# A change to a kernel

A Trainium2 kernel in Tile. Each change is traced through the code before it is run; then its result is given, and at the end why.

## The inputs

From the reference program:

~~~python
kernel_name = 'mk_xattn_ffn_d1_seqx_r4_8e2e26'
~~~

The reference program's inputs, by name, type and shape:

~~~text
x: float32 [4, 512, 256]
ctx_768: float32 [4, 512, 192]
L0_xattn_Wq: float32 [256, 256]
L0_xattn_bq: float32 [256]
L0_xattn_Wk: float32 [192, 256]
L0_xattn_bk: float32 [256]
L0_xattn_Wv: float32 [192, 256]
L0_xattn_bv: float32 [256]
L0_ffn_Wr: float32 [8, 256]
L0_ffn_W1: float32 [8, 1024, 256]
L0_ffn_b1: float32 [8, 1024]
L0_ffn_W2: float32 [8, 256, 1024]
L0_ffn_b2: float32 [8, 256]
~~~

## The kernel

This version passes the check below.

~~~python
from contextlib import ExitStack
import numpy as np
import concourse.bass as bass
import concourse.tile as tile
from concourse import mybir
from concourse.bass import ds
from concourse.masks import make_identity
from concourse._compat import with_exitstack
F32 = mybir.dt.float32
F32R = mybir.dt.float32r
F16 = mybir.dt.float16
I32 = mybir.dt.int32
AF = mybir.ActivationFunctionType
ALU = mybir.AluOpType
AX = mybir.AxisListType
P = 128
NB, S, D, C = 4, 512, 256, 192
H = 256
E, M = 8, 1024
NTOK = NB * S
EPS = 1e-5
NOV = 4
MAXOV = 32
ROW = D + E
RSQRT_MAGIC = float(0x5F3759DF)
EARLY = (0, 1)
OROW_POOL = (0, 1)
OBLK_POOL = ()
NOH = 8
NRING = 15
HOT = 100
VL_POOL = False
@with_exitstack
def tile_xattn_moe(ctx: ExitStack, tc: tile.TileContext, x, ctx_t, w_q, w_v,
                   w1, b1, w2, b2, out):
    nc = tc.nc
    sync, act, dve, pool, pe = nc.sync, nc.scalar, nc.vector, nc.gpsimd, nc.tensor
    const = ctx.enter_context(tc.tile_pool(name="const", bufs=1))
    ring = ctx.enter_context(tc.tile_pool(name="ring", bufs=NRING))
    sm = ctx.enter_context(tc.tile_pool(name="sm", bufs=3))
    wraw = ctx.enter_context(tc.tile_pool(name="wraw", bufs=3))
    wsp = [ctx.enter_context(tc.tile_pool(name="wspa", bufs=8)), None]
    ffn = ctx.enter_context(tc.tile_pool(name="ffn", bufs=2))
    dram = ctx.enter_context(tc.tile_pool(name="dram", bufs=1, space=bass.MemoryType.DRAM))
    ps = ctx.enter_context(tc.tile_pool(name="ps", bufs=2, space=bass.MemoryType.PSUM))
    ps1 = ctx.enter_context(tc.tile_pool(name="ps1", bufs=1, space=bass.MemoryType.PSUM))
    attn = ExitStack()
    ab = attn.enter_context(tc.tile_pool(name="ab", bufs=2))
    ab1 = attn.enter_context(tc.tile_pool(name="ab1", bufs=1))
    def f32(ap):
        return ap.bitcast(F32)
    def mm_hl(o, pairs):
        n = len(pairs)
        for i, (l, r) in enumerate(pairs):
            pe.matmul(o, l, r, start=(i == 0), stop=(i == n - 1))
    def t2k(name, dt=F32R):
        return ring.tile([P, 512], dt, name=name, tag="t2k")
    xts, crs = {}, {}
    def load_x(b):
        xts[b] = ab.tile([P, 4, D], F32, name=f"xt{b}", tag="xt", bufs=4)
        for h in range(2) if b == 0 else (slice(0, 4),):
            ts_ = slice(2 * h, 2 * h + 2) if b == 0 else h
            sync.dma_start(xts[b][:, ts_, :], x[b, :, ts_, :])
    def load_c(b):
        cr = wraw.tile([P, 1024], F32, name=f"cr{b}", tag="raw")
        sync.dma_start(cr, ctx_t[b])
        crs[b] = cr
    load_x(0)
    wq_all = const.tile([P, 2 * D + 2 * (C + 1) + 2 + 2 * E], F32, name="wq_all")
    sync.dma_start(wq_all, w_q)
    o = 2 * D
    wq_sb = wq_all[:, 0:o].rearrange("p (k i) -> p k i", k=2)
    ka_sb = wq_all[:, o:o + 2 * (C + 1)].rearrange("p (k i) -> p k i", k=2)
    o += 2 * (C + 1)
    bq_sb = wq_all[:, o:o + 2]
    wr_sb = wq_all[:, o + 2:o + 2 + 2 * E].rearrange("p (k e) -> p k e", k=2)
    load_c(0)
    stv = wraw.tile([P, 1024], F32, name="stv", tag="raw")
    wv1, wv2, wvb = stv[:, 0:H], stv[:, H:2 * H], stv[:, 2 * H:3 * H]
    sync.dma_start(stv[:, 0:3 * H], w_v)
    for b in range(1, NB):
        load_x(b)
    b1_sb = const.tile([P, E, 8], F32, name="b1_sb")
    sync.dma_start(b1_sb, b1.rearrange("e p m -> p e m"))
    ident = const.tile([P, P], F32, name="ident")
    make_identity(nc, ident)
    iota_c = const.tile([P, P], F32, name="iota_c")
    pool.iota(iota_c, [[1, P]], base=0, channel_multiplier=0, allow_small_or_imprecise_dtypes=True)
    iota_p = const.tile([P, 1], F32, name="iota_p")
    pool.iota(iota_p, [[0, 1]], base=0, channel_multiplier=1, allow_small_or_imprecise_dtypes=True)
    tokid = const.tile([P, 16], F32, name="tokid")
    pool.iota(tokid, [[P, 16]], base=1, channel_multiplier=1, allow_small_or_imprecise_dtypes=True)
    bh = const.tile([P, 2, C + 1], F32R, name="bh")
    bl = const.tile([P, 2, C + 1], F32R, name="bl")
    tb = const.tile([P, 2], F32, name="tb")
    v1h = const.tile([P, H], F32R, name="v1h")
    v1l = const.tile([P, H], F32R, name="v1l")
    v4 = const.tile([P, H], F32R, name="v4")
    v5 = const.tile([P, H], F32R, name="v5")
    SC = 1.0 / 16.0
    def setup_b():
        for i in range(2):
            pb = ps.tile([P, 512], F32, name=f"pb{i}", tag="C")
            for k in range(2):
                pe.matmul(pb[:, 0:C + 1], wq_sb[:, k, i * P:(i + 1) * P], ka_sb[:, k, :],
                          start=(k == 0), stop=(k == 1))
            act.mul(bh[:, i, :], pb[:, 0:C + 1], SC)
            dve.scalar_tensor_tensor(bl[:, i, :], pb[:, 0:C + 1], SC, f32(bh[:, i, :]), op0=ALU.mult, op1=ALU.subtract)
        pbb = ps.tile([P, 512], F32, name="pbb", tag="C")
        for k in range(2):
            pe.matmul(pbb[:, 0:1], ka_sb[:, k, 0:P], bq_sb[:, k:k + 1], start=(k == 0), stop=(k == 1))
        for k in range(2):
            pe.matmul(pbb[0:65, 1:2], ka_sb[:, k, P:C + 1], bq_sb[:, k:k + 1], start=(k == 0), stop=(k == 1))
        dve.tensor_scalar(tb[:, 0:1], pbb[:, 0:1], SC, None, op0=ALU.mult)
        dve.tensor_scalar(tb[0:65, 1:2], pbb[0:65, 1:2], SC, None, op0=ALU.mult)
    def setup_v():
        act.copy(v1h, wv1)
        pool.tensor_tensor(v1l, wv1, f32(v1h), op=ALU.subtract)
        act.copy(v4, wv2)
        act.copy(v5[0:64], wv2[0:64])
        pool.tensor_tensor(v4[64:128], wv2[64:128], f32(v4[64:128]), op=ALU.subtract)
        pool.memset(f32(v5[64:128]), 0.0)
        act.copy(v5[64:65], wvb[64:65])
        wvh = stv[:, 3 * H:4 * H].bitcast(F32R)
        act.copy(wvh[96:97], wvb[96:97])
        pool.tensor_tensor(v5[96:97], wvb[96:97], f32(wvh[96:97]), op=ALU.subtract)
    c5s, q5s = [], []
    for i in range(2):
        q5 = const.tile([P, S], F32R, name=f"q5_{i}")
        pool.memset(f32(q5[64:128]), 0.0)
        q5s.append(q5)
        c5 = const.tile([P, S], F32R, name=f"c5_{i}")
        pool.memset(f32(c5[64:128]), 0.0)
        pool.memset(f32(c5[64:65]), 1.0)
        pool.memset(f32(c5[96:97]), 1.0)
        c5s.append(c5)
    def rstd_of(var, n):
        v = sm.tile([P, n], F32, name=f"rs_v{n}")
        dve.tensor_scalar(v, var, EPS, None, op0=ALU.add)
        it = sm.tile([P, n], I32, name=f"rs_i{n}")
        dve.tensor_scalar(it, v.bitcast(I32), 1, None, op0=ALU.logical_shift_right)
        y = sm.tile([P, n], F32, name=f"rs_y{n}")
        dve.tensor_scalar(y.bitcast(I32), it, -1.0, RSQRT_MAGIC, op0=ALU.mult, op1=ALU.add)
        for _ in range(3):
            t = sm.tile([P, n], F32, name=f"rs_t{n}")
            dve.scalar_tensor_tensor(t, v, -0.5, y, op0=ALU.mult, op1=ALU.mult)
            u = sm.tile([P, n], F32, name=f"rs_u{n}")
            dve.tensor_tensor(u, t, y, op=ALU.mult)
            y2 = sm.tile([P, n], F32, name=f"rs_y{n}")
            dve.scalar_tensor_tensor(y2, u, 1.5, y, op0=ALU.add, op1=ALU.mult)
            y = y2
        return y
    def ln_stats(mv, t, src):
        st = sm.tile([P, 6], F32, name="ln_st")
        dve.bn_stats(st, src)
        dve.bn_aggr(mv[:, t, :], st)
    def ln_scale(mv, n, pl, nm):
        r0 = rstd_of(mv[:, :, 1], n)
        r = pl.tile([P, n], F32, name=f"{nm}_r")
        dve.tensor_copy(r, r0)
        nmr = pl.tile([P, n], F32, name=f"{nm}_m")
        dve.scalar_tensor_tensor(nmr, mv[:, :, 0], -1.0, r, op0=ALU.mult, op1=ALU.mult)
        return r, nmr
    def ln_apply(eng, dst, src, r, nmr, i):
        if eng is act:
            act.activation(dst, src, AF.Identity, bias=nmr[:, i:i + 1], scale=r[:, i:i + 1])
        else:
            eng.tensor_scalar(dst, src, r[:, i:i + 1], nmr[:, i:i + 1], op0=ALU.mult, op1=ALU.add)
    ln1 = {}
    def ln1_stats(bs, nm):
        mv = const.tile([P, 4 * len(bs), 2], F32, name=f"ln1mv{nm}")
        for i, b in enumerate(bs):
            for t in range(4):
                ln_stats(mv, 4 * i + t, xts[b][:, t, :])
        r, nmr = ln_scale(mv, 4 * len(bs), const, f"ln1{nm}")
        for i, b in enumerate(bs):
            ln1[b] = (r, nmr, 4 * i)
    bt = {b: {} for b in range(NB)}
    def prep_norm(b):
        xn = ab1.tile([P, 4, D], F32, name="xn")
        r, nmr, o = ln1[b]
        for t in range(4):
            ln_apply(dve if b == 0 and t % 2 else act, xn[:, t, :], xts[b][:, t, :], r, nmr, o + t)
        bt[b]["xn"] = xn
    def prep_c(b):
        cr = crs[b]
        c1, c2 = cr[:, 0:S], cr[:, S:2 * S]
        c1h = ab.tile([P, S], F32R, name="c1h")
        c1l = ab.tile([P, S], F32R, name="c1l")
        c4 = ab.tile([P, S], F32R, name="c4")
        c5 = c5s[b % 2]
        act.copy(c1h, c1)
        pool.tensor_tensor(c1l, c1, f32(c1h), op=ALU.subtract)
        act.copy(c4, c2)
        pool.tensor_tensor(c5[0:64], c2[0:64], f32(c4[0:64]), op=ALU.subtract)
        bt[b]["c"] = (c1h, c1l, c4, c5)
    def prep_xT(b):
        xn = bt[b]["xn"]
        xh = ab1.tile([P, 2, S], F32R, name="xh")
        xl = ab1.tile([P, 2, S], F32R, name="xl")
        for k in range(2):
            pt = ps.tile([P, 512], F32, name="pt", tag="B")
            for t in range(4):
                pe.transpose(pt[:, t * P:(t + 1) * P], xn[:, t, k * P:(k + 1) * P], ident)
            act.copy(xh[:, k, :], pt)
            dve.tensor_tensor(xl[:, k, :], pt, f32(xh[:, k, :]), op=ALU.subtract)
        bt[b]["xT"] = (xh, xl)
    def prep_v(b, gs=(0, 1)):
        c1h, c1l, c4, c5 = bt[b]["c"]
        bt[b].setdefault("v", [])
        for g in gs:
            vh, vl = t2k("vh"), t2k("vl")
            pv = ps.tile([P, 512], F32, name="pv", tag="A", bufs=3)
            for j in range(2):
                kt = slice((2 * g + j) * P, (2 * g + j + 1) * P)
                mm_hl(pv[:, j * H:(j + 1) * H],
                      [(c1h[:, kt], v1h), (c1l[:, kt], v1h), (c1h[:, kt], v1l), (c4[:, kt], v4),
                       (c5[0:97, kt], v5[0:97])])
            act.copy(vh, pv)
            if VL_POOL:
                vf = ab.tile([P, S], F32, name="vf")
                act.copy(vf, pv)
                pool.tensor_tensor(vl, vf, f32(vh), op=ALU.subtract)
            else:
                dve.tensor_tensor(vl, pv, f32(vh), op=ALU.subtract)
            for j in range(2):
                bt[b]["v"].append((vh[:, j * H:(j + 1) * H], vl[:, j * H:(j + 1) * H]))
    def prep_qa(b):
        xh, xl = bt[b]["xT"]
        q1h, q1l = t2k("q1h"), t2k("q1l")
        prs = [(bh, xh), (bl, xh), (bh, xl)]
        pa = ps.tile([P, 512], F32, name="pa", tag="A", bufs=3)
        mm_hl(pa, [(l[:, k, 0:P], r[:, k, :]) for k in range(2) for l, r in prs])
        act.activation(q1h, pa, AF.Identity, bias=tb[:, 0:1])
        dve.scalar_tensor_tensor(q1l, pa, tb[:, 0:1], f32(q1h), op0=ALU.add, op1=ALU.subtract)
        bt[b]["q"] = (q1h, q1l)
    def prep_qc(b):
        xh, xl = bt[b]["xT"]
        prs = [(bh, xh), (bl, xh), (bh, xl)]
        q4, q5 = t2k("q4"), q5s[b % 2]
        pc = ps.tile([P, 512], F32, name="pc", tag="A", bufs=3)
        mm_hl(pc[0:65], [(l[:, k, P:C + 1], r[:, k, :]) for k in range(2) for l, r in prs])
        act.activation(q5[0:65], pc[0:65], AF.Identity, bias=tb[0:65, 1:2])
        dve.scalar_tensor_tensor(q4[64:128], pc[0:64], tb[0:64, 1:2], f32(q5[0:64]), op0=ALU.add, op1=ALU.subtract)
        act.activation(q4[0:64], pc[0:64], AF.Identity, bias=tb[0:64, 1:2])
        dve.scalar_tensor_tensor(q5[96:97], pc[64:65], tb[64:65, 1:2], f32(q5[64:65]), op0=ALU.add, op1=ALU.subtract)
        bt[b]["q"] += (q4, q5)
    at = {}
    units = [(b, 0, 4) for b in range(NB - 1)] + [(NB - 1, 0, 2), (NB - 1, 2, 2)]
    unit_of = {(u[0], t): u for u in units for t in range(u[1], u[1] + u[2])}
    un = {u: {} for u in units}
    def scores(b, t):
        q1h, q1l, q4, q5 = bt[b]["q"]
        c1h, c1l, c4, c5 = bt[b]["c"]
        q = slice(t * P, (t + 1) * P)
        pss = ps.tile([P, 512], F32, name="pss", tag="A", bufs=3)
        mm_hl(pss, [(q1h[:, q], c1h), (q1l[:, q], c1h), (q1h[:, q], c1l), (q4[:, q], c4),
                    (q5[0:97, q], c5[0:97])])
        nmx = sm.tile([P, 1], F32, name="nmx")
        dve.tensor_reduce(nmx, pss, AX.X, ALU.max, negate=True)
        pr = ab.tile([P, S], F32, name="pr", tag="pr", bufs=3)
        sume = sm.tile([P, 1], F32, name="sume")
        act.activation(pr, pss, AF.Exp, bias=nmx, accum_out=sume)
        rs = sm.tile([P, 1], F32, name="rs")
        dve.reciprocal(rs, sume)
        at[b, t] = (pr, rs)
    def attend_t(b, t):
        pr, rs = at.pop((b, t))
        pp = ps.tile([P, 512], F32, name="pp", tag="B")
        for k in range(4):
            pe.transpose(pp[:, k * P:(k + 1) * P], pr[:, k * P:(k + 1) * P], ident)
        ph = ab.tile([P, S], F32R, name="ph", tag="ph", bufs=3)
        pl = ab.tile([P, S], F32R, name="pl")
        act.copy(ph, pp)
        dve.tensor_tensor(pl, pp, f32(ph), op=ALU.subtract)
        at[b, t] = (ph, pl, rs)
    def attend_v(b, t):
        ph, pl, rs = at.pop((b, t))
        po = ps.tile([P, 512], F32, name="po", tag="C")
        prs = []
        for k in range(4):
            vh, vl = bt[b]["v"][k]
            z = slice(k * P, (k + 1) * P)
            prs += [(ph[:, z], vh), (pl[:, z], vh), (ph[:, z], vl)]
        mm_hl(po[:, 0:H], prs)
        xt = xts[b]
        dve.scalar_tensor_tensor(xt[:, t, :], po[:, 0:H], rs, xt[:, t, :], op0=ALU.mult, op1=ALU.add)
        u = unit_of[b, t]
        if "mv" not in un[u]:
            un[u]["mv"] = sm.tile([P, u[2], 2], F32, name=f"ln2_mv{u[2]}")
        ln_stats(un[u]["mv"], t - u[1], xt[:, t, :])
    base = const.tile([P, E], F32, name="base")
    dve.tensor_scalar(base, iota_c[:, 0:E], 2048.0, None, op0=ALU.mult)
    pad_p = const.tile([P, 1], F32, name="pad_p")
    dve.tensor_scalar(pad_p, iota_p, float(1 - P), None, op0=ALU.add)
    iota16 = const.tile([P, P], F16, name="iota16")
    dve.tensor_copy(iota16, iota_c)
    tri = const.tile([P, P], F16, name="tri")
    dve.tensor_scalar(tri, iota_c, iota_p, None, op0=ALU.is_gt)
    tri32 = const.tile([P, P], F32, name="tri32")
    dve.tensor_scalar(tri32, iota_c, iota_p, None, op0=ALU.is_gt)
    ones16 = const.tile([P, P], F16, name="ones16")
    pool.memset(ones16, 1.0)
    cst_p = const.tile([P, P], F32, name="cst_p")
    dve.tensor_scalar(cst_p, iota_c, 0.0, iota_p, op0=ALU.mult, op1=ALU.add)
    pr8 = ps1.tile([P, 512], F32, name="pr8", tag="R")
    tbl = pr8[:, 384:512]
    val = const.tile([P, P], F32, name="val")
    idx = const.tile([P, P], I32, name="idx")
    idxA = const.tile([P, 16], I32, name="idxA")
    scr = dram.tile([P + NTOK, ROW], F32, name="scr")
    def zero_rows():
        zero = wraw.tile([P, 1024], F32, name="zero", tag="raw")[:, 0:ROW]
        pool.memset(zero, 0.0)
        sync.dma_start(scr[0:P, :], zero)
        sync.dma_start(out[0:P, :], zero[:, 0:D])
    def post_norm(u, eng):
        b, t0, n = u
        xt = xts[b]
        r0 = P + b * S + t0 * P
        sync.dma_start(out[r0:r0 + n * P, :].rearrange("(t p) d -> p t d", p=P), xt[:, t0:t0 + n, :])
        r, nmr = ln_scale(un[u]["mv"], n, sm, f"ln2_{n}")
        xr = ab1.tile([P, n, D], F32, name=f"xr{n}", tag="xr", bufs=2)
        for t in range(n):
            ln_apply(eng, xr[:, t, :], xt[:, t0 + t, :], r, nmr, t)
        sync.dma_start(scr[r0:r0 + n * P, 0:D].rearrange("(t p) d -> p t d", p=P), xr)
        un[u]["xr"] = xr
    def post_router(u):
        b, t0, n = u
        xr = un[u]["xr"]
        x2T = [ab.tile([P, n * P], F32, name=f"x2T{k}", tag="ph", bufs=3) for k in range(2)]
        for k in range(2):
            pt2 = ps.tile([P, 512], F32, name="pt2", tag="B")
            for t in range(n):
                pe.transpose(pt2[:, t * P:(t + 1) * P], xr[:, t, k * P:(k + 1) * P], ident)
            act.copy(x2T[k], pt2[:, 0:n * P])
        un[u]["x2T"] = x2T
    def post_logits(u):
        b, t0, n = u
        x2T = un[u]["x2T"]
        for t in range(n):
            g = 4 * b + t0 + t
            for k in range(2):
                pe.matmul(pr8[:, g * E:(g + 1) * E], x2T[k][:, t * P:(t + 1) * P], wr_sb[:, k, :],
                          start=(k == 0), stop=(k == 1))
    def to_index(dst, v, n):
        z = sm.tile([P, n], F32, name=f"ix_z{n}", bufs=1)
        dve.tensor_scalar(z, v, 0.0, pad_p, op0=ALU.is_equal, op1=ALU.mult)
        z2 = sm.tile([P, n], F32, name=f"ix_w{n}", bufs=1)
        dve.tensor_tensor(z2, z, v, op=ALU.add)
        dve.tensor_scalar(dst, z2, float(P - 1), None, op0=ALU.add)
    rt, oht = {}, {}
    def route_top(u):
        nt, g0 = u[2], 4 * u[0] + u[1]
        lg = pr8[:, g0 * E:(g0 + nt) * E].rearrange("p (t e) -> p t e", e=E)
        def bc(ap):
            return ap.unsqueeze(2).to_broadcast([P, nt, E])
        def t3(name, dt=F32):
            return sm.tile([P, nt, E], dt, name=f"{name}_{nt}", bufs=1)
        def t2(name):
            return sm.tile([P, nt], F32, name=f"{name}_{nt}", bufs=1)
        v8, i8 = t3("v8"), sm.tile([P, nt, E], mybir.dt.uint32, name=f"i8_{nt}", bufs=1)
        for t in range(nt):
            dve.max(v8[:, t, :], lg[:, t, :])
            dve.max_index(i8[:, t, :], v8[:, t, :], lg[:, t, :])
        oh = sm.tile([P, nt, 2, E], F32, name=f"oh_{nt}", bufs=1)
        for j in range(2):
            dve.tensor_tensor(oh[:, :, j, :], iota_c[:, 0:E].unsqueeze(1).to_broadcast([P, nt, E]),
                              i8[:, :, j:j + 1].to_broadcast([P, nt, E]), op=ALU.is_equal)
        msk = t3("msk", F16)
        dve.tensor_tensor(msk, oh[:, :, 0, :], oh[:, :, 1, :], op=ALU.add)
        rt[u] = (oh, msk, v8, t3, t2, bc)
    def route_weights(u):
        nt, g0 = u[2], 4 * u[0] + u[1]
        oh, msk, v8, t3, t2, bc = rt[u]
        d = t3("d")
        dve.tensor_tensor(d, v8, v8[:, :, 0:1].to_broadcast([P, nt, E]), op=ALU.subtract)
        ex = t3("ex")
        act.activation(ex, d, AF.Exp)
        se = t2("se")
        dve.tensor_reduce(se, ex, AX.X, ALU.add)
        rse = t2("rse")
        dve.reciprocal(rse, se)
        pk = sm.tile([P, nt, 2], F32, name=f"pk_{nt}", bufs=1)
        dve.tensor_tensor(pk, ex[:, :, 0:2], rse.unsqueeze(2).to_broadcast([P, nt, 2]), op=ALU.mult)
        den = t2("den")
        dve.tensor_tensor(den, pk[:, :, 0], pk[:, :, 1], op=ALU.add)
        rden = t2("rden")
        dve.reciprocal(rden, den)
        a1, a2 = t3("d"), t3("ex")
        for j, a in enumerate((a1, a2)):
            g = t2(f"g{j}")
            dve.tensor_tensor(g, pk[:, :, j], rden, op=ALU.mult)
            dve.tensor_tensor(a, oh[:, :, j, :], bc(g), op=ALU.mult)
        wt = t3("wt")
        dve.tensor_tensor(wt, a1, a2, op=ALU.add)
        r0 = P + g0 * P
        sync.dma_start(scr[r0:r0 + nt * P, D:ROW].rearrange("(t p) d -> p t d", p=P), wt)
    def route_rank(u):
        nt, msk = u[2], rt[u][1]
        mf = msk.rearrange("p t e -> p (t e)")
        rk = pr8[:, 128:128 + nt * E]
        for j in range(nt):
            pe.matmul(rk[:, j * E:nt * E], ones16 if j else tri, mf[:, 0:(nt - j) * E],
                      start=(j == 0), stop=(j == nt - 1))
        cn = pr8[:, 256:256 + E]
        for j in range(nt):
            pe.matmul(cn, ones16, mf[:, j * E:(j + 1) * E], start=(j == 0), stop=(j == nt - 1))
    def route_slots(u):
        nt, g0 = u[2], 4 * u[0] + u[1]
        oh, msk, _, t3, _, _ = rt[u]
        rk, cn = pr8[:, 128:128 + nt * E], pr8[:, 256:256 + E]
        sl = t3("sl")
        dve.tensor_tensor(sl, rk.rearrange("p (t e) -> p t e", e=E), base.unsqueeze(1).to_broadcast([P, nt, E]), op=ALU.add)
        so = sm.tile([P, nt, 2, E], F32, name=f"so_{nt}", bufs=1)
        dve.tensor_tensor(so, oh, sl.unsqueeze(2).to_broadcast([P, nt, 2, E]), op=ALU.mult)
        s2 = sm.tile([P, nt, 2], F32, name=f"s2_{nt}", bufs=1)
        dve.tensor_reduce(s2, so, AX.X, ALU.add)
        si = sm.tile([P, 2 * nt], I32, name=f"si_{nt}", bufs=1)
        dve.tensor_copy(si, s2.rearrange("p t a -> p (t a)"))
        ri = sm.tile([P, 2 * nt], I32, name=f"ri_{nt}", bufs=1)
        dve.tensor_scalar(ri, si, 127, None, op0=ALU.bitwise_and)
        bi = sm.tile([P, 2 * nt], I32, name=f"bi_{nt}", bufs=1)
        dve.tensor_scalar(bi, si, 7, None, op0=ALU.logical_shift_right)
        rf = sm.tile([P, 2 * nt], F32, name=f"rf_{nt}", bufs=1)
        dve.tensor_copy(rf, ri)
        bf = sm.tile([P, 2 * nt], F32, name=f"bf_{nt}", bufs=1)
        dve.tensor_copy(bf, bi)
        dve.tensor_tensor(base, cn, base, op=ALU.add)
        if u == units[NB - 2]:
            for e in EARLY:
                dve.tensor_scalar(base[:, e:e + 1], base[:, e:e + 1], 2048.0 * e + 256.0, None, op0=ALU.max)
        ohs = []
        for t in range(nt):
            for j in range(2):
                c, g = 2 * t + j, g0 + t
                orow = sm.tile([P, P], F16, name="orow", bufs=NOH)
                (pool if u[0] in OROW_POOL else dve).tensor_scalar(orow, iota16, rf[:, c:c + 1], None, op0=ALU.is_equal)
                oblk = sm.tile([P, P], F16, name="oblk", bufs=NOH)
                (pool if u[0] in OBLK_POOL else dve).tensor_scalar(oblk, iota16, bf[:, c:c + 1], tokid[:, g:g + 1],
                                                                   op0=ALU.is_equal, op1=ALU.mult)
                ohs.append((orow, oblk))
        oht[u] = ohs
    def route_table(u):
        ohs = oht[u]
        mm_hl(tbl, ohs)
        if u == units[0]:
            dve.tensor_copy(val, tbl)
        else:
            dve.tensor_tensor(val, tbl, val, op=ALU.add)
        if u == units[NB - 2]:
            iA = idxA.rearrange("p (e j) -> p e j", j=2)
            for i, e in enumerate(EARLY):
                to_index(iA[:, i, :], val[:, 16 * e:16 * e + 2], 2)
        if u == units[-1]:
            to_index(idx, val, P)
    w1v = w1.rearrange("e p k m -> e p (k m)")
    w2v = w2.rearrange("e p k m -> e p (k m)")
    def wtile(name, i, dt=F32R):
        return wsp[i].tile([P, 1024], dt, name=name, tag=f"w{i}", bufs=8)
    def weights(e, lo=dve):
        o = []
        for n in range(4):
            r = wraw.tile([P, 1024], F32, name=f"wr{n}", tag="raw")
            src = (w1v, w2v)[n // 2]
            sync.dma_start(r, src[e, :, (n % 2) * 1024:(n % 2 + 1) * 1024])
            h, l = wtile(f"wh{n}", e % 2), wtile(f"wl{n}", e % 2)
            for i in range(2):
                z = slice(i * 512, (i + 1) * 512)
                act.copy(h[:, z], r[:, z])
                lo.tensor_tensor(l[:, z], r[:, z], f32(h[:, z]), op=ALU.subtract)
            o.append((h, l))
        return o
    def gather(ixs, rows=NTOK):
        xgs = []
        for j, ix in enumerate(ixs):
            xg = ffn.tile([P, ROW], F32, name=f"xg{j}", tag="xg", bufs=6)
            pool.indirect_dma_start(xg[:], None, scr[0:P + rows, :], bass.IndirectOffsetOnAxis(ap=ix, axis=0))
            xgs.append(xg)
        return xgs
    def fetch(e, ixs, b2b, rows=NTOK):
        return dict(e=e, ixs=ixs, b2b=b2b, xgs=gather(ixs, rows))
    def stage1(jb):
        jb["ws"] = ws[jb["e"]]
        px = ps.tile([P, 2, 256], F32, name="px", tag="B")
        for j, xg in enumerate(jb["xgs"]):
            for k in range(2):
                pe.transpose(px[:, k, j * P:(j + 1) * P], xg[:, k * P:(k + 1) * P], ident)
        gh = ffn.tile([P, 2, 256], F32R, name="gxh")
        gl = ffn.tile([P, 2, 256], F32R, name="gxl")
        act.copy(gh, px)
        dve.tensor_tensor(gl, px, f32(gh), op=ALU.subtract)
        jb.update(gh=gh, gl=gl, wcols=[])
        for xg in jb["xgs"]:
            wc = sm.tile([P, 1], F32, name="wc", bufs=6)
            pool.tensor_copy(wc, xg[:, D + jb["e"]:D + jb["e"] + 1])
            jb["wcols"].append(wc)
    def stage2(jb, gs=(0, 1, 2, 3)):
        e, xh, xl = jb["e"], jb["gh"], jb["gl"]
        jb.setdefault("h", [])
        for g in gs:
            phh = ps.tile([P, 2, 256], F32, name="phh", tag="A", bufs=3)
            for i in range(2):
                m = slice((2 * g + i) * P, (2 * g + i + 1) * P)
                mm_hl(phh[:, i, :], [(w[:, m], r[:, k, :]) for k in range(2)
                                     for w, r in ((jb["ws"][k][0], xh), (jb["ws"][k][1], xh), (jb["ws"][k][0], xl))])
            gg = ffn.tile([P, 2, 256], F32, name="gg")
            for i in range(2):
                act.activation(gg[:, i, :], phh[:, i, :], AF.Gelu, bias=b1_sb[:, e, 2 * g + i:2 * g + i + 1])
            hh = t2k("hh").rearrange("p (a b) -> p a b", a=2)
            hl = t2k("hl").rearrange("p (a b) -> p a b", a=2)
            dve.tensor_copy(hh, gg)
            dve.tensor_tensor(hl, gg, f32(hh), op=ALU.subtract)
            jb["h"].append((hh, hl))
    def finish(py, ix, wcol, b2b):
        y = ffn.tile([P, H], F32, name="y", bufs=3)
        dve.tensor_tensor(y, py, b2b, op=ALU.add)
        yw = y
        dve.tensor_scalar(yw, y, wcol, None, op0=ALU.mult)
        pool.indirect_dma_start(out[:], bass.IndirectOffsetOnAxis(ap=ix, axis=0), yw[:], None, compute_op=ALU.add)
    def stage3(jb, js=(0, 1)):
        for j in js:
            t = slice(j * P, (j + 1) * P)
            py = ps.tile([P, 512], F32, name="py", tag="C")
            prs = []
            for m in range(8):
                (hh, hl), (wh, wl) = jb["h"][m // 2], jb["ws"][2 + m // 4]
                r = slice((m % 4) * H, (m % 4 + 1) * H)
                prs += [(hh[:, m % 2, t], wh[:, r]), (hl[:, m % 2, t], wh[:, r]), (hh[:, m % 2, t], wl[:, r])]
            mm_hl(py[:, 0:H], prs)
            finish(py[:, 0:H], jb["ixs"][j], jb["wcols"][j], jb["b2b"])
    def load_b2(src):
        b2b = ffn.tile([P, H], F32, name="b2b", bufs=2)
        sync.dma_start(b2b, src.to_broadcast([P, H]))
        return b2b
    def ov_list():
        pv = ps1.tile([P, 512], F32, name="pv_t", tag="R")
        pe.transpose(pv[:, 0:P], val, ident)
        vT = const.tile([P, P], F32, name="vT")
        dve.tensor_copy(vT, pv[:, 0:P])
        ci = const.tile([P, 1], I32, name="ov_ci")
        dve.tensor_copy(ci, iota_p)
        cj = const.tile([P, 1], I32, name="ov_cj")
        dve.tensor_scalar(cj, ci, 15, None, op0=ALU.bitwise_and)
        cf = const.tile([P, 1], F32, name="ov_cf")
        dve.tensor_copy(cf, cj)
        ge = const.tile([P, 1], F32, name="ov_ge")
        dve.tensor_scalar(ge, cf, 3.5, None, op0=ALU.is_gt)
        vd = const.tile([P, 1], F32, name="ov_vd")
        dve.scalar_tensor_tensor(vd, vT[:, 0:1], 0.0, ge, op0=ALU.is_gt, op1=ALU.mult)
        pe.matmul(pv[:, 128:129], tri32, vd, start=True, stop=True)
        pos = const.tile([P, 1], F32, name="ov_pos")
        dve.tensor_copy(pos, pv[:, 128:129])
        oh = const.tile([P, MAXOV], F32, name="ov_oh")
        dve.tensor_scalar(oh, iota_c[:, 0:MAXOV], pos, vd, op0=ALU.is_equal, op1=ALU.mult)
        pe.matmul(pv[:, 160:160 + MAXOV], vT, oh, start=True, stop=True)
        pe.matmul(pv[:, 200:200 + MAXOV], cst_p, oh, start=True, stop=True)
        ones32 = const.tile([P, P], F32, name="ov_ones")
        dve.memset(ones32, 1.0)
        pe.matmul(pv[:, 240:241], ones32, vd, start=True, stop=True)
        vo = const.tile([P, MAXOV], F32, name="ov_val")
        dve.tensor_copy(vo, pv[:, 160:160 + MAXOV])
        ixo = const.tile([P, MAXOV], I32, name="ov_ix")
        to_index(ixo, vo, MAXOV)
        ec = const.tile([P, MAXOV + 1], I32, name="ov_ec")
        dve.tensor_copy(ec[:, 0:MAXOV], pv[:, 200:200 + MAXOV])
        dve.tensor_copy(ec[:, MAXOV:MAXOV + 1], pv[:, 240:241])
        ee = const.tile([P, MAXOV], I32, name="ov_ee")
        dve.tensor_scalar(ee, ec[:, 0:MAXOV], 4, None, op0=ALU.logical_shift_right)
        ef = const.tile([P, MAXOV], F32, name="ov_ef")
        dve.tensor_copy(ef, ee)
        return ixo, ee, ef, ec
    def ov_load(ix, ereg, efc, i):
        wp = []
        for n in range(4):
            r = wtile(f"ow{n}", i, F32)
            src = (w1v, w2v)[n // 2]
            sync.dma_start(r, src[ds(ereg, 1), :, (n % 2) * 1024:(n % 2 + 1) * 1024].rearrange("o p f -> p (o f)"))
            wp.append(r)
        b1t = ffn.tile([P, 8], F32, name="ov_b1", bufs=NOV)
        sync.dma_start(b1t, b1[ds(ereg, 1)].rearrange("o p m -> p (o m)"))
        return dict(ix=ix, wp=wp, b1t=b1t, b2b=load_b2(b2[ds(ereg, 1), :]), efc=efc)
    def ov_1(jb):
        (xg,) = gather([jb["ix"]])
        px = ps.tile([P, 2, P], F32, name="px", tag="B")
        for k in range(2):
            pe.transpose(px[:, k, :], xg[:, k * P:(k + 1) * P], ident)
        xT = ffn.tile([P, 2, P], F32, name="ov_xT")
        act.copy(xT, px)
        wc8 = ffn.tile([P, E], F32, name="ov_w8")
        dve.scalar_tensor_tensor(wc8, iota_c[:, 0:E], jb["efc"], xg[:, D:ROW], op0=ALU.is_equal, op1=ALU.mult)
        wcol = ffn.tile([P, 1], F32, name="ov_wc", bufs=NOV)
        dve.tensor_reduce(wcol, wc8, AX.X, ALU.add)
        jb.update(xT=xT, wcol=wcol)
    def ov_2(jb):
        wp, xT, b1t = jb["wp"], jb["xT"], jb["b1t"]
        gg = [t2k(f"ov_g{g}", F32).rearrange("p (a b) -> p a b", a=4) for g in range(2)]
        for g in range(2):
            ph = ps.tile([P, 4, P], F32, name="ph_o", tag="A", bufs=3)
            for i in range(4):
                m = slice((4 * g + i) * P, (4 * g + i + 1) * P)
                mm_hl(ph[:, i, :], [(wp[k][:, m], xT[:, k, :]) for k in range(2)])
            for i in range(4):
                act.activation(gg[g][:, i, :], ph[:, i, :], AF.Gelu, bias=b1t[:, 4 * g + i:4 * g + i + 1])
        jb["g"] = gg
    def ov_3(jb):
        gg, wp = jb["g"], jb["wp"]
        py = ps.tile([P, 512], F32, name="py", tag="C")
        mm_hl(py[:, 0:H], [(gg[m // 4][:, m % 4, :], wp[2 + m // 4][:, (m % 4) * H:(m % 4 + 1) * H]) for m in range(8)])
        finish(py[:, 0:H], jb["ix"], jb["wcol"], jb["b2b"])
    ws, b2s = {}, {}
    def take(e, h):
        c = e * 16 + 2 * h
        return fetch(e, [idx[:, c:c + 1], idx[:, c + 1:c + 2]], b2s[e])
    def hot(f, *a):
        with tc.high_priority(offset=HOT):
            f(*a)
    man = tc.manual_schedule(engines={mybir.EngineType.PE})
    man.__enter__()
    tiles = [(b, t) for b in range(NB) for t in range(4)]
    ln1_stats([0], "a")
    setup_b()
    prep_c(0)
    setup_v()
    prep_norm(0)
    prep_v(0, (0,))
    prep_xT(0)
    prep_qa(0)
    prep_qc(0)
    load_c(1)
    ln1_stats([1], "b")
    prep_v(0, (1,))
    scores(0, 0)
    scores(0, 1)
    prep_norm(1)
    prep_c(1)
    prep_xT(1)
    ln1_stats([2, 3], "c")
    zero_rows()
    fill = {(b, t, i): [] for b in range(NB) for t in range(4) for i in (0, 1, 2)}
    def plan(b, t, i, f, *a):
        fill[b, t, i].append((f, a))
    for b in range(NB - 1):
        n, u = b + 1, units[b]
        plan(b, 0, 1, prep_qa, n)
        plan(b, 1, 1, prep_qc, n)
        plan(b, 2, 1, prep_v, n, (0,))
        plan(b, 3, 2, prep_v, n, (1,))
        if b + 2 < NB:
            plan(b, 2, 0, load_c, b + 2)
            plan(b, 2, 0, prep_norm, b + 2)
            plan(b, 3, 1, prep_c, b + 2)
            plan(b, 3, 1, prep_xT, b + 2)
        plan(n, 0, 0, post_norm, u, pool)
        if n < NB - 1:
            plan(n, 1, 2, post_router, u)
            plan(n, 2, 2, post_logits, u)
            plan(n, 2, 2, route_top, u)
            plan(n, 3, 2, route_weights, u)
            plan(n + 1, 0, 1, route_rank, u)
            plan(n + 1, 0, 1, route_slots, u)
            plan(n + 1, 2, 1, route_table, u)
    def w0():
        b2s[0] = load_b2(b2[0:1, :])
        ws[0] = weights(0, pool)
    plan(2, 1, 0, w0)
    u = units[NB - 2]
    plan(3, 0, 2, post_router, u)
    plan(3, 1, 1, post_logits, u)
    plan(3, 1, 2, hot, route_top, u)
    plan(3, 2, 2, route_weights, u)
    plan(3, 2, 2, hot, route_rank, u)
    plan(3, 2, 2, hot, route_slots, u)
    plan(3, 2, 0, post_norm, units[-2], act)
    plan(3, 3, 1, post_router, units[-2])
    plan(3, 3, 2, hot, route_table, u)
    for b in range(NB):
        for t in range(4):
            g = 4 * b + t
            for f, a in fill[b, t, 0]:
                f(*a)
            hot(attend_t, b, t)
            if g + 2 < 16:
                hot(scores, *tiles[g + 2])
            for f, a in fill[b, t, 1]:
                f(*a)
            hot(attend_v, b, t)
            for f, a in fill[b, t, 2]:
                f(*a)
    ua, ub = units[-2:]
    j0 = fetch(0, [idxA[:, 0:1], idxA[:, 1:2]], b2s[0], rows=(NB - 1) * S)
    b2s[1] = load_b2(b2[1:2, :])
    j1 = fetch(1, [idxA[:, 2:3], idxA[:, 3:4]], b2s[1], rows=(NB - 1) * S)
    post_norm(ub, act)
    post_logits(ua)
    route_top(ua)
    route_rank(ua)
    route_slots(ua)
    route_weights(ua)
    post_router(ub)
    post_logits(ub)
    attn.close()
    wsp[1] = ctx.enter_context(tc.tile_pool(name="wspb", bufs=8))
    hot(route_top, ub)
    stage1(j0)
    stage2(j0, (0, 1))
    ws[1] = weights(1)
    route_table(ua)
    hot(route_rank, ub)
    hot(route_slots, ub)
    hot(route_weights, ub)
    stage2(j0, (2, 3))
    stage1(j1)
    hot(route_table, ub)
    stage2(j1)
    stage3(j0)
    order = [(0, 1), (1, 1)] + [(e, h) for e in range(2, E) for h in range(2)]
    fetched = []
    def fetch_next():
        if order:
            e, h = order.pop(0)
            if e not in b2s:
                b2s[e] = load_b2(b2[e:e + 1, :])
            fetched.append(take(e, h))
            fetched[-1]["h_"] = h
    for _ in range(3):
        fetch_next()
    ixo, ee, ef, ec = ov_list()
    spe = [mybir.EngineType.SP]
    why = "an expert's number, below 8 by construction"
    regs = [nc.values_load(ee[0:1, j:j + 1], engines=spe, min_val=0, max_val=E - 1,
                           skip_runtime_bounds_check_because=why) for j in range(NOV)]
    ovs = []
    def ov_next(i):
        j = len(ovs)
        ovs.append(ov_load(ixo[:, j:j + 1], regs[j], ef[:, j:j + 1], i))
    prev = j1
    cur = fetched.pop(0)
    stage1(cur)
    while cur is not None:
        fetch_next()
        e, h = cur["e"], cur["h_"]
        if e == 1 or (h == 1 and 1 < e < E - 1):
            ws[e + 1] = weights(e + 1)
        if e == E - 1:
            ov_next(0)
        new = fetched.pop(0) if fetched else None
        stage2(cur)
        if new is not None:
            stage1(new)
        else:
            ov_1(ovs[0])
        stage3(prev)
        prev, cur = cur, new
    ov_2(ovs[0])
    stage3(prev)
    for j in range(NOV):
        if j + 2 < NOV:
            ov_next(1)
        if j + 1 < NOV:
            ov_1(ovs[j + 1])
            ov_2(ovs[j + 1])
        ov_3(ovs[j])
    man.__exit__(None, None, None)
    n_ov = nc.values_load(ec[0:1, MAXOV:MAXOV + 1], min_val=0, max_val=MAXOV,
                          skip_runtime_bounds_check_because="at most 32 blocks by construction")
    with tc.For_i(NOV, n_ov, 1) as i:
        ixc = ffn.tile([P, 1], I32, name="lp_ix")
        dve.tensor_copy(ixc, ixo[:, ds(i, 1)])
        efc = ffn.tile([P, 1], F32, name="lp_ef")
        dve.tensor_copy(efc, ef[:, ds(i, 1)])
        ereg = nc.values_load(ee[0:1, ds(i, 1)], engines=spe, min_val=0, max_val=E - 1,
                              skip_runtime_bounds_check_because=why)
        jb = ov_load(ixc[:, 0:1], ereg, efc, 0)
        ov_1(jb)
        ov_2(jb)
        ov_3(jb)
def _layouts(i):
    f = lambda n: np.asarray(i[n])
    rows = lambda a: a.reshape(2, P, -1).transpose(1, 0, 2).reshape(P, -1)
    ka = np.concatenate([f("L0_xattn_Wk"), f("L0_xattn_bk")[None]], 0)
    wv, ct = f("L0_xattn_Wv"), f("ctx_768").transpose(0, 2, 1)
    bv = np.zeros((P, H), np.float32)
    bv[64] = bv[96] = f("L0_xattn_bv")
    return {
        "x": f("x").reshape(NB, 4, P, D).transpose(0, 2, 1, 3),
        "ctx_t": np.concatenate([ct[:, :P], np.concatenate([ct[:, P:], ct[:, P:]], 1)], 2),
        "w_q": np.concatenate([rows(f("L0_xattn_Wq").T), rows(ka.T), rows(f("L0_xattn_bq")), rows(f("L0_ffn_Wr").T)], 1),
        "w_v": np.concatenate([wv[:P], np.concatenate([wv[P:], wv[P:]], 0), bv], 1),
        "w1": f("L0_ffn_W1").transpose(0, 2, 1).reshape(E, 2, P, M).transpose(0, 2, 1, 3),
        "b1": f("L0_ffn_b1").reshape(E, 8, P).transpose(0, 2, 1),
        "w2": f("L0_ffn_W2").transpose(0, 2, 1).reshape(E, 8, P, H).transpose(0, 2, 1, 3),
        "b2": f("L0_ffn_b2"),
    }
def kernel(**inputs):
    import concourse.bacc as bacc
    from concourse.bass_utils import run_bass_kernel_spmd
    nc = bacc.Bacc("TRN2", target_bir_lowering=False, num_devices=1)
    arrays, aps = {}, {}
    for name, a in _layouts(inputs).items():
        a = np.ascontiguousarray(a)
        arrays[f"in_{name}"] = a
        aps[name] = nc.dram_tensor(f"in_{name}", a.shape, mybir.dt.from_np(a.dtype), kind="ExternalInput").ap()
    o = nc.dram_tensor("out_0", (NTOK + P, D), F32, kind="ExternalOutput").ap()
    with tile.TileContext(nc) as tc:
        tile_xattn_moe(tc, out=o, **aps)
    r = run_bass_kernel_spmd(nc, [arrays], core_ids=[0])
    return r.results[0]["out_0"][P:].reshape(NB, S, D)
~~~

## The check

Each version is built for the chip and then run in the instruction-level simulator with its race detector on. The run must end, and the outputs must be finite and agree with the reference within bounds. A version can fail by a data race, a semaphore race, a deadlock, NaN or inf, wrong values, a read of memory that it has not written, or a refusal by the build. The simulator fills memory that was never written with NaN and refuses most reads of bytes that still belong to an earlier tile. Tile gives a tile its slot at its first write; tiles of one tag take their slots in the order in which the code first writes them, while other ready work may be reordered; a deadlock over slots is found when the kernel is built.

## Change 1, to the kernel above

~~~diff
--- before.py
+++ after.py
@@ -615,7 +615,7 @@
     def hot(f, *a):
         with tc.high_priority(offset=HOT):
             f(*a)
-    man = tc.manual_schedule(engines={mybir.EngineType.PE})
+    man = tc.manual_schedule(engines={mybir.EngineType.PE,mybir.EngineType.SP,mybir.EngineType.DVE,mybir.EngineType.Activation,mybir.EngineType.Pool})
     man.__enter__()
     tiles = [(b, t) for b in range(NB) for t in range(4)]
     ln1_stats([0], "a")
@@ -806,3 +806,4 @@
         tile_xattn_moe(tc, out=o, **aps)
     r = run_bass_kernel_spmd(nc, [arrays], core_ids=[0])
     return r.results[0]["out_0"][P:].reshape(NB, S, D)
+TCKW=dict(schedule_with_timeline_sim=True)
~~~

### Trace

1. Hunk one: the engine set given to `tc.manual_schedule` grows from `{PE}` to PE, SP, DVE, Activation and Pool. It touches no buffer, bank, shape or index; it alters the issue order of everything between `man.__enter__()` and `man.__exit__`. Hunk two: a module-level `TCKW=dict(schedule_with_timeline_sim=True)` after `kernel`.

2. `TCKW`: nothing printed reads the name; the call `tile.TileContext(nc)` is given no such argument. No printed line is altered by it.

3. Hunk one: before, only PE was held to code order, and ready work on the other four could overtake a blocked instruction. Now each queue follows the code. A first write that waits for a slot therefore holds all later work on its engine. The question for each tag: does a first write wait for a reader that stands behind it through some chain of queues?

4. Tag `raw`, 3 slots: the order is cr0, stv, cr1, zero, cr2, cr3, wr0.. of `weights(0)`. `zero` needs cr0, read in `prep_c(0)` earlier. cr2 needs stv, read in `setup_v` earlier. cr3 needs cr1, read in `prep_c(1)` earlier. wr1 and wr2 need cr2 and cr3, read at fills (0,3,1) and (1,3,1), before (2,1,0). Each reader precedes its waiter, so the tag closes.

5. Tag `ph`, 3 slots: `post_router` takes two x2T tiles. At (3,3,1) the ph of `attend_t(3,3)` makes three live. At (n,2) one ph joins two x2T tiles before `post_logits`. The peak is 3, which fits.

6. Tag `t2k`, 15 slots: seven tiles per batch give 28, j0 takes 29 to 36 and j1 37 to 44. Tile 44 (`hl` of g=3) needs a j0 tile, read by `stage3(j0)` behind it in code. The writer is DVE, the reader is PE. PE's phh matmuls do not need hl, and `stage3(j0)` needs two `py` slots of tag C, which has 2 and whose earlier `po` tiles were read by earlier DVE work. PE runs ahead and frees tile 29, so DVE resumes. An oversubscription of one, but no cycle.

7. Tag `b2b`, `bufs=2`: b2s[0] and b2s[1] hold both slots. The three `fetch_next()` calls before the loop take (0,1), (1,1), (2,0); the third runs `load_b2(b2[2:3, :])` on SP. It needs b2s[0] released, whose last reader is `finish` of job (0,1). With `cur=(0,1), prev=j1` in trip one, job (0,1) becomes `prev` in trip two, so `stage3((0,1))` stands at the end of trip two. SP stops here until then.

8. Trip two has `cur=(1,1)`, so `e == 1` and `weights(2)` is traced before `stage2(cur)`. Its `sync.dma_start(r, ...)` lines stand behind the blocked b2b load on SP. `act.copy(h[:, z], r[:, z])` waits for that data. ACT is now held in front of the Gelu activations of `stage2((1,1))`.

9. Can PE still reach `stage3((0,1))` in trip two? It must first issue all four groups of `stage2((1,1))`. Each takes a `phh` of tag A, `bufs=3`. Groups 0 to 2 can obtain slots; group 3 needs the phh of group 0 released, read by `act.activation(gg[:, i, :], phh[:, i, :], AF.Gelu, ...)`, which stands behind the held `act.copy`. PE stops.

10. The cycle: SP's b2b load waits for `finish((0,1))`, which waits for PE's `stage3((0,1))`, which stands behind PE's group 3, which waits for ACT's Gelu, which stands behind ACT's copy, which waits for SP's DMA behind the b2b load. The Trainium skill's PSUM page calls ScalarE's queue strict FIFO, so in hardware too no Gelu would pass the held `act.copy`.

11. A second cycle exists without b2b: tag `w0` has 8 slots, all held by ws[0]. The n=0 and n=1 pairs are free after `stage2((0,1))`, but `wh2` needs a slot from ws[0][2] or ws[0][3], read in `stage3((0,1))`. Again `act.copy` precedes the Gelu that PE needs first. In the previous form ACT could take the Gelu first, and SP later loads could pass the b2b load.

12. Weighing: no operand, shape or value changes, so wrong values and refusals of instructions have no source. The cycles of steps 10 and 11 rest on code order alone and hold on every schedule with all five queues in order. The expected failure is a deadlock over slots, found when the kernel is built.

Verdict before the run: it deadlocks (chance of passing: 4 in 100).

### Result

The version deadlocked.

~~~text
DeadlockException: Deadlock detected!
Tile b2b_2388 (needed by I-2389, InstDMACopy from kernel.py::534) is waiting for a slot of tag 'b2b' (without tag= or offset=, a tile's tag is its name) of pool 'ffn' (bufs=2); all of that tag's slots are held by b2b_1177, b2b_1865.
Tile phh_2727 (needed by I-2728, InstMatmult from kernel.py::55) is waiting for a slot of tag 'A' of pool 'ps' (bufs=3); all of that tag's slots are held by phh_2667, phh_2687, phh_2707.
If the tiles on a line above must be live at the same time, raise bufs= for their tag or give some of them another tag.
  line 805, in kernel: with tile.TileContext(nc) as tc:
~~~

## Trying a fix

Steps 7 to 11 found this. `b2b_2388` is expert 2's bias, held out by experts 0 and 1 (`bufs=2`); `phh_2727` is group 3 of `stage2((1,1))`, held out by groups 0 to 2 (`bufs=3`). The repair needs a third `b2b` slot and `stage3((0,1))` before `weights(2)`.

~~~diff
--- before.py
+++ after.py
@@ -531,5 +531,5 @@
             finish(py[:, 0:H], jb["ixs"][j], jb["wcols"][j], jb["b2b"])
     def load_b2(src):
-        b2b = ffn.tile([P, H], F32, name="b2b", bufs=2)
+        b2b = ffn.tile([P, H], F32, name="b2b", bufs=3)
         sync.dma_start(b2b, src.to_broadcast([P, H]))
         return b2b
@@ -739,6 +739,8 @@
     stage1(cur)
     while cur is not None:
+        e, h = cur["e"], cur["h_"]
+        if e == 1:
+            stage3(prev)
         fetch_next()
-        e, h = cur["e"], cur["h_"]
         if e == 1 or (h == 1 and 1 < e < E - 1):
             ws[e + 1] = weights(e + 1)
@@ -751,5 +753,6 @@
         else:
             ov_1(ovs[0])
-        stage3(prev)
+        if e != 1:
+            stage3(prev)
         prev, cur = cur, new
     ov_2(ovs[0])
~~~

With expert 0's last job finished first in trip two, later bias loads keep at most three `b2b` tiles live, the overflow loads included, and `weights(2)` finds `w0` free. The third slot costs 1 KiB per partition, which should fit. Tag `t2k` still reaches 16 tiles against 15 slots, but PE can reach `stage3` past the held DVE write. A hidden ordering fault in the overflow tail is the main remaining risk. Chance of passing: 82 in 100.

The patched version passed the check.

The run confirms that with both changes together the build finds no cycle and the check passes; neither was tested alone, and the patched version was not run on a chip. The patch cures the fault for the check and keeps all five engines in code order. Its cost is a changed code order: `stage3((0,1))` now stands before `stage2((1,1))`. Tag `t2k` still reaches 16 tiles against `NRING = 15` in other trips; one more slot would mend that if space allows.

## Why change 1 failed

The rule comes from the code and the message: with all five engines in `tc.manual_schedule`, each queue keeps code order, so a first write that waits for a slot holds its whole queue. It is safe where the last reader of the old tile, and everything that reader waits for, does not stand behind it.

Before the change, `engines={mybir.EngineType.PE}` protected these lines: SP could pass the held bias load, and ACT could take a Gelu before the weight copies.

On a chip. The build stops while the instructions are being ordered, so no program exists and nothing reaches a chip.

The trace in hindsight. The verdict before the run was right, and by the true cause. Steps 7 to 10 decided it, and they hold.

Step 6 also holds: `t2k` is over by one slot without a cycle, and the patched version passed with `NRING` unchanged.

Step 11's second cycle, over tag `w0`, follows from the code but is absent from the message, and it was not run alone. The patched version keeps those eight slots and the fixed orders. It lacks that cycle because `stage3((0,1))` now stands before `weights(2)`.

To carry over. When a change fixes the order of further queues, take each first write whose tag is full, find the last reader that frees its slot, and follow what stands ahead of that reader on every fixed queue. Here a `b2b` load on SP came before weight loads that PE's earlier work needed through ACT.
